# A change to a kernel

A Trainium2 kernel in Tile for eight cores. Each change is traced through the code before it is run; then its result is given, and at the end why.

## The inputs

From the reference program:

~~~python
kernel_name = 'mk_decoder_preln_d1_seqx_r8_ab15ef'
~~~

The reference program's inputs, by name, type and shape, before any split over the cores:

~~~text
x: bfloat16 [64, 64, 256]
ctx_512: bfloat16 [64, 64, 64]
L0_attn_Wq: bfloat16 [16, 256, 16]
L0_attn_bq: bfloat16 [16, 16]
L0_attn_Wk: bfloat16 [4, 256, 16]
L0_attn_bk: bfloat16 [4, 16]
L0_attn_Wv: bfloat16 [4, 256, 16]
L0_attn_bv: bfloat16 [4, 16]
L0_xattn_Wc: bfloat16 [256, 256]
L0_xattn_bc: bfloat16 [256]
L0_ffn_gate_weight: bfloat16 [64, 256]
L0_ffn_Wg: bfloat16 [64, 176, 256]
L0_ffn_Wu: bfloat16 [64, 176, 256]
L0_ffn_Wd: bfloat16 [64, 256, 176]
L0_ffn_Sg: bfloat16 [352, 256]
L0_ffn_Su: bfloat16 [352, 256]
L0_ffn_Sd: bfloat16 [256, 352]
~~~

## The kernel

This version passes the check below.

~~~python
import numpy as np
import ml_dtypes
import concourse.tile as tile
from concourse import bass, mybir
from concourse.libnrt import ArmIdentity, get_fabric
BF = mybir.dt.bfloat16
F32 = mybir.dt.float32
F16 = mybir.dt.float16
I32 = mybir.dt.int32
ALU = mybir.AluOpType
AF = mybir.ActivationFunctionType
AX = mybir.AxisListType
GROUPS = [list(range(8))]
NT = 4
WLOW = 150
SKEW = 12
NEG = -1.0e30
def input_shard_spec():
    c = ("core_a", "core_b", "hbm")
    return {
        "L0_ffn_Wg": (c, None, None),
        "L0_ffn_Wu": (c, None, None),
        "L0_ffn_Wd": (c, None, None),
    }
def enc(u):
    return np.where(u < 2048, u - 2048, u - 2047)
class Blob:
    def __init__(self):
        self.parts = []
        self.at = {}
        self.n = 0
    def add(self, name, arr):
        a = np.zeros((128, arr.shape[1]), np.float32)
        a[: arr.shape[0]] = arr
        self.parts.append(a)
        self.at[name] = (self.n, arr.shape[0], arr.shape[1])
        self.n += arr.shape[1]
    def array(self):
        return np.concatenate(self.parts, axis=1)
def make_blobs():
    p = np.arange(128)
    f0, b0, f1, h1 = Blob(), Blob(), Blob(), Blob()
    f0.add("ident_f", np.eye(128))
    gm = np.zeros((128, 4))
    gm[p, (p % 64) // 16] = 0.25
    f0.add("gmask", gm)
    vm = np.zeros((128, 2))
    vm[p, p // 64] = 1.0
    f0.add("vmask", vm)
    b0.add("idup", (p[:, None] % 64 == p[None, :] % 64).astype(np.float32))
    q = np.arange(64)
    mq = np.where(q[None, :] > q[:, None], NEG, 0.0)
    b0.add("maskq", np.tile(mq, (2, 1)))
    mk = np.where(q[:, None] > q[None, :], NEG, 0.0)
    b0.add("maskk", np.tile(mk, (2, 1)))
    sel = np.zeros((128, 2, 2, 128))
    for half in range(2):
        for m in range(2):
            for pp in range(2):
                for g2 in range(2):
                    sel[64 * half + m * 4 + 2 * pp + g2, m, pp, 64 * g2:64 * g2 + 64] = -1.0
    b0.add("sel", sel.reshape(128, 512))
    r32 = np.arange(32)
    j, e = r32 // 8, r32 % 8
    f1.add("lt", ((e[:, None] == e[None, :]) & (j[:, None] < j[None, :])).astype(np.float32))
    f1.add("ta", (e[:, None] == e[None, :]).astype(np.float32))
    f1.add("e8", (e[:, None] == np.arange(8)[None, :]).astype(np.float32))
    kk = np.arange(96)
    kch, ke = kk // 8, kk % 8
    f1.add("md", (ke[:, None] == np.arange(8)[None, :]).astype(np.float32))
    ma = np.zeros((96, 6))
    ma[kk, ke // 2] = 1.0
    ma[kk, 4 + ke // 4] = 1.0
    f1.add("ma", ma)
    f1.add("d8", np.tile(np.eye(8).reshape(1, 64), (128, 1)))
    sa = np.zeros((96, 2, 8, 128))
    for cl in range(8):
        c = kch * 8 + cl
        for i in range(96):
            if c[i] < 64:
                sa[i, 0, cl, 64 * (ke[i] % 2) + c[i]] = 1.0
            else:
                sa[i, 1, cl, 32 * (ke[i] % 4) + c[i] - 64] = 1.0
    h1.add("sa", sa.reshape(96, 2048))
    for h in range(2):
        ue = np.zeros((128, 8, 4, 4))
        for qq in range(4):
            for jj in range(4):
                n = 512 * (4 * h + jj) + 64 * (2 * qq + p // 64) + p % 64
                ue[:, :, qq, jj] = enc(n)[:, None]
        h1.add("uenc%d" % h, ue.reshape(128, 128))
    return f0, b0, f1, h1
def make_core_tables():
    p = np.arange(128)
    tid = np.zeros((8, 128, 4), np.float32)
    for r in range(8):
        for t in range(4):
            tid[r, :, t] = 512 * (2 * t + p // 64) + 64 * r + p % 64
    it = np.zeros((2, 8, 2, 128), np.float32)
    for h in range(2):
        for r in range(8):
            for t in range(2):
                it[h, r, t] = enc(512 * (4 * h + 2 * t + p // 64) + 64 * r + p % 64)
    return tid, it.reshape(2, 2048).astype(np.float16)
def kernel(tc: tile.TileContext, ins: dict, outs: list) -> None:
    nc = tc.nc
    out = outs[0]
    V, S, P, T, Y = nc.vector, nc.scalar, nc.gpsimd, nc.tensor, nc.sync
    pid = nc.sync.partition_id()
    from contextlib import ExitStack
    with ExitStack() as es:
        cp = es.enter_context(tc.tile_pool(name="cp", bufs=1))
        wk = es.enter_context(tc.tile_pool(name="wk", bufs=4))
        lt = es.enter_context(tc.tile_pool(name="lt", bufs=1))
        dr = es.enter_context(tc.tile_pool(name="dr", bufs=1, space=bass.MemoryType.DRAM))
        psA = es.enter_context(tc.tile_pool(name="psA", bufs=2, space=bass.MemoryType.PSUM))
        psB = es.enter_context(tc.tile_pool(name="psB", bufs=2, space=bass.MemoryType.PSUM))
        psC = es.enter_context(tc.tile_pool(name="psC", bufs=2, space=bass.MemoryType.PSUM))
        rw = es.enter_context(tc.tile_pool(name="rw", bufs=1))
        rx_cm = tc.tile_pool(name="rx", bufs=1)
        rx = rx_cm.__enter__()
        def pb(shape, dt=F32):
            return psB.tile(shape, dt, tag="b", name="pb")
        def pc(shape, dt=F32):
            return psC.tile(shape, dt, tag="c", name="pc")
        def pa(shape, dt=F32):
            return psA.tile(shape, dt, tag="a", name="pa")
        cs = {}
        def blob(name, b, dt, eng):
            npdt = {BF: ml_dtypes.bfloat16, F16: np.float16, F32: np.float32}[dt]
            t = cp.tile([128, b.n], dt, name="c_" + name)
            d = nc.inline_tensor(b.array().astype(npdt), name="k_" + name)
            eng.dma_start(out=t[:], in_=d[:])
            for k, (o, rows, n) in b.at.items():
                cs[k] = t[0:rows, o:o + n]
        f0, b0, f1, h1 = make_blobs()
        wq_b = cp.tile([128, 16, 2, 16], BF, name="wq_b")
        wk_b = cp.tile([128, 4, 2, 16], BF, name="wk_b")
        wv_b = cp.tile([128, 4, 2, 16], BF, name="wv_b")
        xt = cp.tile([128, NT, 256], BF, name="xt")
        cx = rw.tile([128, NT, 2, 64], BF, name="cx")
        cv = rw.tile([128, 8, 64], BF, name="cv")
        xv = ins["x"][:].rearrange("(t c r) s e -> c r s t e", r=8, c=2)
        cxv = ins["ctx_512"][:].rearrange("(t c r) s e -> c r s t e", r=8, c=2)
        cvv = ins["ctx_512"][:].rearrange("(b r) s e -> r s b e", r=8)
        blob("f0", f0, F32, S)
        Y.dma_start(out=xt[0:64, :, :], in_=xv[0, bass.ds(pid, 1)].rearrange("r s t e -> s (r t) e"))
        S.dma_start(out=wk_b[:], in_=ins["L0_attn_Wk"][:].rearrange("h (p k) d -> p h (k d)", k=2))
        Y.dma_start(out=xt[64:128, :, :], in_=xv[1, bass.ds(pid, 1)].rearrange("r s t e -> s (r t) e"))
        S.dma_start(out=wv_b[:], in_=ins["L0_attn_Wv"][:].rearrange("h (p k) d -> p h (k d)", k=2))
        S.dma_start(out=wq_b[:], in_=ins["L0_attn_Wq"][:].rearrange("h (p k) d -> p h (k d)", k=2))
        warm = cp.tile([128, 1], F32, name="warm")
        V.memset(warm[:], 0.0)
        S.activation(warm[:], warm[:], AF.Exp)
        bqk = cp.tile([128, 3], BF, name="bqk")
        bqv = ins["L0_attn_bq"][:].rearrange("(g m i) (d o) -> m i g d o", m=2, i=2, o=1)
        for m in range(2):
            for i in range(2):
                P.dma_start(out=bqk[64 * i:64 * i + 64, m:m + 1], in_=bqv[m, i])
        bkv = ins["L0_attn_bk"][:].rearrange("h (d o) -> (h d) o", o=1)
        for i in range(2):
            P.dma_start(out=bqk[64 * i:64 * i + 64, 2:3], in_=bkv)
        bvr = cp.tile([128, 64], BF, name="bvr")
        Y.dma_start(out=bvr[:], in_=ins["L0_attn_bv"][:].rearrange("(o h) d -> o (h d)", o=1).to_broadcast([128, 64]))
        blob("b0", b0, BF, Y)
        for c in range(2):
            Y.dma_start(out=cx[64 * c:64 * c + 64, :, 0, :], in_=cxv[c, bass.ds(pid, 1)].rearrange("r s t e -> s (r t) e"))
        for h in range(2):
            Y.dma_start(out=cv[64 * h:64 * h + 64, :, :], in_=cvv[bass.ds(pid, 1)].rearrange("r s b e -> s (r b) e"))
        wc_b = rw.tile([128, 2, 256], BF, name="wc_b")
        Y.dma_start(out=wc_b[:], in_=ins["L0_xattn_Wc"][:].rearrange("(a p) i -> p a i", p=128))
        bcr = cp.tile([1, 256], BF, name="bcr")
        Y.dma_start(out=bcr[:], in_=ins["L0_xattn_bc"][:].rearrange("(o h) -> o h", o=1))
        gt_b = cp.tile([64, 256], BF, name="gt_b")
        Y.dma_start(out=gt_b[:], in_=ins["L0_ffn_gate_weight"][:])
        sg_b = rw.tile([88, 2, 4, 256], BF, name="sg_b")
        Y.dma_start(out=sg_b[:, 0], in_=ins["L0_ffn_Sg"][:].rearrange("(a p) i -> p a i", p=88))
        Y.dma_start(out=sg_b[:, 1], in_=ins["L0_ffn_Su"][:].rearrange("(a p) i -> p a i", p=88))
        sd_b = rw.tile([128, 2, 352], BF, name="sd_b")
        Y.dma_start(out=sd_b[:], in_=ins["L0_ffn_Sd"][:].rearrange("(a p) i -> p a i", p=128))
        tidt, itt = make_core_tables()
        tid_d = nc.inline_tensor(tidt, name="k_tid")
        it_d = nc.inline_tensor(itt, name="k_it")
        wg_b = rx.tile([88, 2, 16, 256], BF, name="wg_b")
        wd_b = rx.tile([128, 16, 176], BF, name="wd_b")
        Y.dma_start(out=wg_b[:, 0], in_=ins["L0_ffn_Wg"][:].rearrange("e (a p) i -> p (e a) i", p=88))
        Y.dma_start(out=wg_b[:, 1], in_=ins["L0_ffn_Wu"][:].rearrange("e (a p) i -> p (e a) i", p=88))
        Y.dma_start(out=wd_b[:], in_=ins["L0_ffn_Wd"][:].rearrange("e (a p) i -> p (e a) i", p=128))
        blob("f1", f1, F32, Y)
        blob("h1", h1, F16, Y)
        tid = cp.tile([128, 4], F32, name="tid")
        Y.dma_start(out=tid[:], in_=tid_d[bass.ds(pid, 1), :, :].rearrange("r p t -> (r p) t"))
        it = cp.tile([128, 2048], F16, name="it")
        Y.dma_start(out=it[:], in_=it_d[0:1, :].to_broadcast([128, 2048]))
        idf = cs["ident_f"]
        idb = cp.tile([128, 128], BF, name="idb")
        idh = cp.tile([128, 128], F16, name="idh")
        ones = cp.tile([128, 128], BF, name="ones")
        mhalf = cp.tile([128, 1], F32, name="mhalf")
        V.memset(mhalf[:], -0.5)
        bias = cp.tile([128, 256], BF, name="bias")
        wq = cp.tile([128, 2, 256], BF, name="wq")
        wkv = cp.tile([128, 2, 192], BF, name="wkv")
        bqf = cp.tile([128, 2], F32, name="bqf")
        bkg = cp.tile([128, 4], F32, name="bkg")
        xb = cp.tile([128, NT, 256], F32, name="xb")
        mts = []
        for i in range(4):
            m_ = cp.tile([128, 128], F32, name=f"mt{i}")
            V.memset(m_[:], 0.0)
            mts.append(m_)
        V.memset(ones[:], 1.0)
        V.memset(bias[:], 0.0)
        for k in range(2):
            for dup in range(2):
                V.tensor_copy(wkv[:, k, 64 * dup:64 * dup + 64].rearrange("e (h d) -> e h d", d=16), wk_b[:, :, k, :])
            V.tensor_copy(wkv[:, k, 128:192].rearrange("e (h d) -> e h d", d=16), wv_b[:, :, k, :])
        V.tensor_copy(idb[:], idf)
        V.tensor_copy(idh[:], idf)
        for k in range(2):
            V.tensor_copy(wq[:, k, :].rearrange("e (i g d) -> e i g d", i=4, g=4), wq_b[:].rearrange("e (g i) k d -> e i k g d", i=4)[:, :, k])
        V.tensor_copy(bqf[:], bqk[:, 0:2])
        V.tensor_scalar(out=bkg[:], in0=cs["gmask"], scalar1=bqk[:, 2:3], scalar2=None, op0=ALU.mult)
        vb1 = cp.tile([128, 8, 2, 2, 17], F16, name="vb1")
        vb2 = cp.tile([128, 8, 2, 2, 17], F16, name="vb2")
        for vb in (vb1, vb2):
            P.tensor_copy(vb[:, :, :, :, 16], cs["vmask"].unsqueeze(1).unsqueeze(1).to_broadcast([128, 8, 2, 2]))
        kb2 = cp.tile([128, 8, 4, 64], F16, name="kb2")
        wcT = cp.tile([128, 2, 256], BF, name="wcT")
        gtT = cp.tile([128, 2, 64], F32, name="gtT")
        sgT = cp.tile([128, 2, 2, 352], BF, name="sgT")
        sdT = cp.tile([88, 4, 256], BF, name="sdT")
        def mask_k(dst, src, bk):
            for g in range(4):
                if bk:
                    S.activation(dst[:, :, g, :], src, AF.Identity, scale=cs["gmask"][:, g:g + 1], bias=bkg[:, g:g + 1])
                else:
                    S.activation(dst[:, :, g, :], src, AF.Copy, scale=cs["gmask"][:, g:g + 1])
        def setup_x():
            V.tensor_copy(bias[0:1, :], bcr[:])
        def add_bv(t):
            P.tensor_tensor(out=xb[:, t].rearrange("p (g i d) -> p g i d", g=4, i=4), in0=xt[:, t].rearrange("p (g i d) -> p g i d", g=4, i=4),
                            in1=bvr[:].rearrange("p (g d) -> p g d", g=4).unsqueeze(2).to_broadcast([128, 4, 4, 16]), op=ALU.add)
        def setup_cross():
            for t in range(NT):
                P.tensor_copy(cx[:, t, 1, :], cx[:, t, 0, :])
            for t in range(NT):
                pt = pb([128, 128], BF)
                T.transpose(pt[:], cx[:, t].rearrange("p a d -> p (a d)"), idb[:])
                mask_k(kb2[:, 2 * t:2 * t + 2], pt[:].rearrange("p (c k) -> p c k", c=2), False)
            for b in range(8):
                P.tensor_tensor(out=vb2[:, b, :, :, 0:16], in0=cv[:, b].rearrange("p (a g d) -> p a g d", a=2, g=2),
                                in1=cs["vmask"].unsqueeze(1).unsqueeze(3).to_broadcast([128, 2, 2, 16]), op=ALU.mult)
            for i in range(2):
                pt = pb([128, 256], BF)
                for o in range(2):
                    T.transpose(pt[:, 128 * o:128 * o + 128], wc_b[:, o, 128 * i:128 * i + 128], idb[:])
                S.copy(wcT[:, i, :], pt[:])
        def setup_router():
            pt = pb([128, 2, 64], BF)
            for i in range(2):
                T.transpose(pt[:, i, :], gt_b[:, 128 * i:128 * i + 128], idb[0:64, 0:64])
            S.copy(gtT[:], pt[:])
        def setup_shared():
            for gu in range(2):
                pt = pb([128, 2, 352], BF)
                for i in range(2):
                    for a in range(4):
                        T.transpose(pt[:, i, 88 * a:88 * a + 88], sg_b[:, gu, a, 128 * i:128 * i + 128], idb[0:88, 0:88])
                S.copy(sgT[:, gu], pt[:])
            pt = pb([88, 4, 256], BF)
            for a in range(4):
                for o in range(2):
                    T.transpose(pt[:, a, 128 * o:128 * o + 128], sd_b[:, o, 88 * a:88 * a + 88], idb[:])
            S.mul(sdT[:], pt[:], 0.5)
        mi = [0]
        def attn_core(qT, kb, vb, causal):
            sc = pa([128, 2, 2, 256])
            halves = [slice(64 * h, 64 * h + 64) for h in range(2)]
            if causal:
                for h, r in enumerate(halves):
                    T.matmul(sc[:, h].rearrange("p m (g k) -> p (m g) k", g=4), lhsT=cs["idup"][r, :], rhs=cs["maskq"][r, :].unsqueeze(1).to_broadcast([64, 8, 64]), start=True, stop=False, skip_group_check=True)
            for m in range(2):
                for h, r in enumerate(halves):
                    for c in range(2):
                        T.matmul(sc[64 * c:64 * c + 64, h, m, :], lhsT=qT[r, m, 64 * c:64 * c + 64], rhs=kb[r, c, :, :].rearrange("p g k -> p (g k)"),
                                 start=(not causal and m == 0), stop=True, skip_group_check=True)
            mt = mts[mi[0] % 4]
            mi[0] += 1
            V.tensor_reduce(out=mt[:].rearrange("p (h x) -> p h x", h=2)[:, :, 0:8],
                            in_=sc[:].rearrange("p h m (g k) -> p h (m g) k", g=4), axis=AX.X, op=ALU.max)
            yield
            mp = pb([128, 128])
            T.transpose(mp[:], mt[:], idf)
            mT = wk.tile([128, 128], BF, tag="mT", name="mT")
            S.copy(mT[:], mp[:])
            yield
            st = pa([128, 2, 2, 2, 2, 64])
            if causal:
                for h, r in enumerate(halves):
                    T.matmul(st[:, h].rearrange("p c a m q -> p (c a m) q"), lhsT=cs["idup"][r, :], rhs=cs["maskk"][r, :].unsqueeze(1).to_broadcast([64, 8, 64]), start=True, stop=False, skip_group_check=True)
            for pp in range(2):
                for m in range(2):
                    for h, r in enumerate(halves):
                        T.matmul(st[:, h, :, pp, m, :], lhsT=cs["sel"][r, (m * 2 + pp) * 128:(m * 2 + pp) * 128 + 128],
                                 rhs=mT[r, :].rearrange("p (c q) -> p c q", c=2), start=(not causal and pp == 0 and m == 0), stop=False, skip_group_check=True)
            for c in range(2):
                for pp in range(2):
                    for h, r in enumerate(halves):
                        T.matmul(st[:, h, c, pp], lhsT=kb[r, c, 2 * pp:2 * pp + 2, :].rearrange("p g k -> p (g k)"),
                                 rhs=qT[r, :, 64 * c:64 * c + 64], start=False, stop=True, skip_group_check=True)
            pT = wk.tile([128, 2, 2, 2, 2, 64], F16, tag="pT", name="pT", bufs=3)
            S.activation(pT[:], st[:], AF.Exp)
            yield
            o = pb([128, 2, 2, 2, 2, 17])
            for h in range(2):
                for pp in range(2):
                    for m in range(2):
                        for c in range(2):
                            T.matmul(o[64 * c:64 * c + 64, pp, :, m, h, :], lhsT=pT[:, h, c, pp, m, :],
                                     rhs=vb[:, c, pp].rearrange("p g d -> p (g d)"), start=True, stop=True, skip_group_check=True)
            ov = o[:].rearrange("p a g m h d -> p (a g m h) d")
            rs = wk.tile([128, 16], F32, tag="rs", name="rs")
            V.reciprocal(rs[:], ov[:, :, 16])
            on = wk.tile([128, 256], F32, tag="on", name="on", bufs=2)
            V.tensor_tensor(out=on[:].rearrange("p (h d) -> p h d", d=16), in0=ov[:, :, 0:16], in1=rs[:].unsqueeze(2).to_broadcast([128, 16, 16]), op=ALU.mult)
            return on
        def layernorm(x, out):
            st = wk.tile([128, 6], F32, tag="bst", name="bst")
            V.bn_stats(st[:], x)
            mv = wk.tile([128, 2], F32, tag="bmv", name="bmv")
            V.bn_aggr(mv[:], st[:])
            rstd = wk.tile([128, 1], F32, tag="rstd", name="rstd")
            V.tensor_scalar(out=rstd[:], in0=mv[:, 1:2], scalar1=1e-5, scalar2=None, op0=ALU.add)
            P.tensor_tensor(out=rstd[:], in0=rstd[:], in1=mhalf[:], op=ALU.pow)
            oa_, ia_ = out(x)
            V.tensor_scalar(out=oa_, in0=ia_, scalar1=mv[:, 0:1], scalar2=rstd[:], op0=ALU.subtract, op1=ALU.mult)
        def split(pt):
            hi = wk.tile([128, 2, 128], BF, tag="hi", name="hi")
            S.copy(hi[:], pt[:])
            lo = wk.tile([128, 2, 128], BF, tag="lo", name="lo")
            V.tensor_tensor(out=lo[:], in0=pt[:], in1=hi[:], op=ALU.subtract)
            return hi, lo
        x2 = cp.tile([128, NT, 256], F32, name="x2")
        acs = cp.tile([88, NT, 4, 128], BF, name="acs")
        h3b = cp.tile([128, NT, 256], BF, name="h3b")
        W = cp.tile([128, NT, 64], F32, name="W")
        WT = cp.tile([64, 8, 64], F32, name="WT")
        def attn_tile(t, first=False):
            xn = wk.tile([128, 256], F32, tag="xn", name="xn", bufs=3)
            layernorm(xt[:, t, :], lambda x: (xn[:], x))
            if first:
                setup_x()
            yield
            pt = pb([128, 2, 128])
            for k in range(2):
                T.transpose(pt[:, k, :], xn[:].rearrange("p (f k) -> p k f", k=2)[:, k, :], idf)
            xs = split(pt)
            yield
            add_bv(t)
            pq = pb([128, 512])
            for m in range(3):
                for k in range(2):
                    for x_ in range(2):
                        T.matmul(pq[:, 128 * m:128 * m + 128], lhsT=wq[:, k, 128 * m:128 * m + 128] if m < 2 else wkv[:, k, 0:128], rhs=xs[x_][:, k, :],
                                 start=(m == 0 and k == 0 and x_ == 0), stop=(k == 1 and x_ == 1), skip_group_check=True)
            for c in range(2):
                for k in range(2):
                    for x_ in range(2):
                        for d in range(2):
                            T.matmul(pq[64 * d:64 * d + 64, 384 + 64 * c:448 + 64 * c], lhsT=xs[x_][:, k, 64 * c:64 * c + 64], rhs=wkv[:, k, 128:192],
                                     start=False, stop=(k == 1 and x_ == 1), skip_group_check=True)
            qT = wk.tile([128, 2, 128], F16, tag="qT", name="qT")
            for m in range(2):
                S.activation(qT[:, m, :], pq[:, 128 * m:128 * m + 128], AF.Identity, bias=bqf[:, m:m + 1])
            kb = wk.tile([128, 2, 4, 64], F16, tag="kb", name="kb")
            mask_k(kb, pq[:, 256:384].rearrange("p (c k) -> p c k", c=2), True)
            for c in range(2):
                V.tensor_tensor(out=vb1[:, 2 * t + c, :, :, 0:16], in0=pq[:, 384 + 64 * c:448 + 64 * c].rearrange("p (a g d) -> p a g d", a=2, g=2),
                                in1=cs["vmask"].unsqueeze(1).unsqueeze(3).to_broadcast([128, 2, 2, 16]), op=ALU.mult)
            yield
            on = yield from attn_core(qT, kb, vb1[:, 2 * t:2 * t + 2], True)
            yield
            x1 = wk.tile([128, 256], F32, tag="x1", name="x1")
            P.tensor_tensor(out=x1[:], in0=on[:], in1=xb[:, t, :], op=ALU.add)
            if first:
                setup_cross()
            x2n = wk.tile([128, 256], F16, tag="x2n", name="x2n")
            layernorm(x1[:], lambda x: (x2n[:].rearrange("p (i g d) -> p g i d", i=4, g=4), x.rearrange("p (g i d) -> p g i d", i=4, g=4)))
            yield
            pt = pb([128, 2, 128], F16)
            for m in range(2):
                T.transpose(pt[:, m, :], x2n[:, 128 * m:128 * m + 128], idh[:])
            qT = wk.tile([128, 2, 128], F16, tag="qT", name="qT")
            S.copy(qT[:], pt[:])
            yield
            on = yield from attn_core(qT, kb2[:, 2 * t:2 * t + 2], vb2[:, 2 * t:2 * t + 2], False)
            yield
            pt = pb([128, 2, 128])
            for k in range(2):
                T.transpose(pt[:, k, :], on[:, 128 * k:128 * k + 128], idf)
            os = split(pt)
            yield
            px = pb([128, 256])
            T.matmul(px[:], lhsT=ones[:], rhs=bias[:], start=True, stop=False)
            for k in range(2):
                for x_ in range(2):
                    T.matmul(px[:], lhsT=os[x_][:, k, :], rhs=wcT[:, k, :], start=False, stop=(k == 1 and x_ == 1))
            V.tensor_tensor(out=x2[:, t, :], in0=px[:], in1=x1[:], op=ALU.add)
            yield
            if first:
                setup_router()
                setup_shared()
            h3 = wk.tile([128, 256], F32, tag="xn", name="h3", bufs=3)
            layernorm(x2[:, t, :], lambda x: (h3[:], x))
            P.tensor_copy(h3b[:, t, :], h3[:])
            yield
            pt = pb([128, 2, 128])
            for k in range(2):
                T.transpose(pt[:, k, :], h3[:, 128 * k:128 * k + 128], idf)
            h3T = wk.tile([128, 2, 128], F32, tag="h3T", name="h3T", bufs=3)
            S.copy(h3T[:], pt[:])
            h3Tb = wk.tile([128, 2, 128], BF, tag="h3Tb", name="h3Tb")
            S.copy(h3Tb[:], pt[:])
            yield
            pl = pb([128, 64])
            for k in range(2):
                T.matmul(pl[:], lhsT=h3T[:, k, :], rhs=gtT[:, k, :], start=(k == 0), stop=(k == 1))
            g8 = wk.tile([128, 8], F32, tag="g8", name="g8")
            V.tensor_reduce(out=g8[:], in_=pl[:].rearrange("p (g e) -> p g e", g=8), axis=AX.X, op=ALU.max)
            s8 = wk.tile([128, 8], F32, tag="s8", name="s8")
            V.max(s8[:], g8[:])
            nm = wk.tile([128, 1], F32, tag="nm", name="nm")
            V.tensor_scalar(out=nm[:], in0=s8[:, 0:1], scalar1=-1.0, scalar2=None, op0=ALU.mult)
            ex = wk.tile([128, 64], F32, tag="ex", name="ex")
            sm = wk.tile([128, 1], F32, tag="sm", name="sm")
            S.activation(ex[:], pl[:], AF.Exp, bias=nm[:], accum_out=sm[:])
            gmk = wk.tile([128, 8], F32, tag="gmk", name="gmk")
            V.tensor_scalar(out=gmk[:], in0=g8[:], scalar1=s8[:, 2:3], scalar2=None, op0=ALU.is_ge)
            tm = wk.tile([128, 64], F32, tag="tm", name="tm")
            V.tensor_tensor(out=tm[:].rearrange("p (g e) -> p g e", g=8), in0=ex[:].rearrange("p (g e) -> p g e", g=8),
                            in1=gmk[:].unsqueeze(2).to_broadcast([128, 8, 8]), op=ALU.mult)
            t8 = wk.tile([128, 8], F32, tag="t8", name="t8")
            V.max(t8[:], tm[:])
            rsm = wk.tile([128, 1], F32, tag="rsm", name="rsm")
            V.reciprocal(rsm[:], sm[:])
            w0 = wk.tile([128, 64], F32, tag="w0", name="w0")
            V.scalar_tensor_tensor(out=w0[:], in0=tm[:], scalar=t8[:, 5:6], in1=tm[:], op0=ALU.is_ge, op1=ALU.mult)
            V.tensor_scalar(out=W[:, t, :], in0=w0[:], scalar1=rsm[:], scalar2=None, op0=ALU.mult)
            yield
            pt = pb([64, 128])
            T.transpose(pt[:], W[:, t, :], idf)
            S.copy(WT[:, 2 * t:2 * t + 2, :], pt[:].rearrange("e (c s) -> e c s", c=2))
            yield
            pg, pu = pb([88, 4, 128]), pb([88, 4, 128])
            for gu, dst in ((0, pg), (1, pu)):
                for a in range(4):
                    for k in range(2):
                        T.matmul(dst[:, a, :], lhsT=sgT[:, gu, k, 88 * a:88 * a + 88], rhs=h3Tb[:, k, :], start=(k == 0), stop=(k == 1), skip_group_check=True)
            th = wk.tile([88, 4, 128], F32, tag="th", name="th", bufs=2)
            S.activation(th[:], pg[:], AF.Tanh, scale=0.5)
            V.scalar_tensor_tensor(out=th[:], in0=th[:], scalar=1.0, in1=pg[:], op0=ALU.add, op1=ALU.mult)
            V.tensor_tensor(out=acs[:, t], in0=th[:], in1=pu[:], op=ALU.mult)
        hbuf = dr.tile([4096, 256], BF, name="hbuf")
        wxs = [cp.tile([32, 8, 64], F32, name="wx%d" % h) for h in range(2)]
        def exchange(h):
            with tc.collective(replica_groups=GROUPS, shared_outs=[wxs[h][:]], sems=1) as cc:
                n = 0
                for jl in range(4):
                    n += cc.remote_dma_broadcast_einops(wxs[h][8 * jl:8 * jl + 8], WT[:, 4 * h + jl, :], remote_sem=cc.sems[0], rearrange="R (S e) s -> S e R s")
                cc.wait_inc(cc.sems[0], n, acquire=[wxs[h][:]])
            hv = hbuf[2048 * h:2048 * h + 2048, :]
            hj = hv.rearrange("(j r s) f -> j r s f", j=4, r=8)
            with tc.collective(replica_groups=GROUPS, shared_outs=[hv], sems=1) as cc:
                n = 0
                for jl in range(4):
                    c, t = jl % 2, 2 * h + jl // 2
                    n += cc.remote_dma_broadcast_einops(hj[jl], h3b[64 * c:64 * c + 64, t, :], remote_sem=cc.sems[0], repeat="R p f -> S R p f")
                cc.wait_inc(cc.sems[0], n, acquire=[hv])
        Ms, cums, rcs, pos_ = [], [], [], []
        st8 = cp.tile([32, 4], F32, name="st8")
        def positions(h):
            wxf = wxs[h][:].rearrange("p r s -> p (r s)")
            M = cp.tile([32, 512], F16, name="M%d" % h)
            rc = cp.tile([32, 1], F32, name="rc%d" % h)
            V.tensor_scalar(out=M[:], in0=wxf, scalar1=0.0, scalar2=0.0, op0=ALU.is_gt, op1=ALU.add, accum_out=rc[:])
            po = pb([32, 2])
            T.matmul(po[:, 0:1], lhsT=cs["lt"], rhs=rc[:], start=True, stop=(h == 0), skip_group_check=True)
            T.matmul(po[:, 1:2], lhsT=cs["ta"], rhs=rc[:], start=False, stop=(h == 0), skip_group_check=True)
            if h:
                T.matmul(po[:, 0:1], lhsT=cs["ta"], rhs=rcs[0][:], start=False, stop=True, skip_group_check=True)
                T.matmul(po[:, 1:2], lhsT=cs["ta"], rhs=rcs[0][:], start=False, stop=True, skip_group_check=True)
            bt = cp.tile([32, 2], F32, name="bt%d" % h)
            V.tensor_copy(bt[:], po[:])
            cum = cp.tile([32, 512], F32, name="cum%d" % h)
            V.tensor_tensor_scan(out=cum[:], data0=M[:], data1=M[:], initial=bt[:, 0:1], op0=ALU.add, op1=ALU.max)
            junk = wk.tile([32, 512], F32, tag="junk", name="junk", bufs=1)
            V.tensor_scalar(out=junk[:], in0=cum[:], scalar1=95.0, scalar2=0.0, op0=ALU.is_lt, op1=ALU.add, accum_out=st8[:, h:h + 1])
            junk = wk.tile([32, 512], F32, tag="junk", name="junk", bufs=1)
            V.tensor_scalar(out=junk[:], in0=cum[:], scalar1=bt[:, 1:2], scalar2=0.0, op0=ALU.is_lt, op1=ALU.add, accum_out=st8[:, 2 + h:3 + h])
            Ms.append(M)
            cums.append(cum)
            rcs.append(rc)
            pos_.append(bt)
        wgT = cp.tile([128, 8, 2, 2, 176], BF, name="wgT")
        wdT = cp.tile([88, 8, 2, 256], BF, name="wdT")
        def weights():
            for e in range(8):
                with tc.high_priority(offset=-WLOW):
                    pt = pc([128, 2, 2, 176], BF)
                    for gu in range(2):
                        for k in range(2):
                            for a in range(2):
                                T.transpose(pt[:, gu, k, 88 * a:88 * a + 88], wg_b[:, gu, 2 * e + a, 128 * k:128 * k + 128], idb[0:88, 0:88])
                    V.tensor_copy(wgT[:, e], pt[:])
                yield
                with tc.high_priority(offset=-WLOW):
                    pt = pc([88, 2, 256], BF)
                    for a in range(2):
                        for o in range(2):
                            T.transpose(pt[:, a, 128 * o:128 * o + 128], wd_b[:, 2 * e + o, 88 * a:88 * a + 88], idb[:])
                    S.mul(wdT[:, e], pt[:], 0.5)
                yield
        def silu(dst, pg, shape, tag):
            th = wk.tile(shape, F32, tag=tag, name=tag, bufs=2)
            S.activation(th[:], pg[:, 0], AF.Tanh, scale=0.5)
            V.scalar_tensor_tensor(out=th[:], in0=th[:], scalar=1.0, in1=pg[:, 0], op0=ALU.add, op1=ALU.mult)
            V.tensor_tensor(out=dst, in0=th[:], in1=pg[:, 1], op=ALU.mult)
        I16 = mybir.dt.int16
        def experts(h):
            wxf = wxs[h][:].rearrange("p r s -> p (r s)")
            sl = lt.tile([32, 512], F32, name="sl")
            V.scalar_tensor_tensor(out=sl[:], in0=cums[h][:], scalar=95.0, in1=Ms[h][:], op0=ALU.is_le, op1=ALU.mult)
            wm = lt.tile([32, 512], F32, name="wm")
            V.tensor_tensor(out=wm[:], in0=sl[:], in1=wxf, op=ALU.mult)
            V.tensor_tensor(out=sl[:], in0=sl[:], in1=cums[h][:], op=ALU.mult)
            ptt = pc([128, 2, 4, 32])
            for q in range(4):
                T.transpose(ptt[:, 0, q, :], sl[:, 128 * q:128 * q + 128], idf[0:32, 0:32])
                T.transpose(ptt[:, 1, q, :], wm[:, 128 * q:128 * q + 128], idf[0:32, 0:32])
            yield
            perm = [ptt[:, i].rearrange("p q (j e) -> p q j e", e=8) for i in range(2)]
            def eqj(t):
                return t.rearrange("p (e q j) -> p q j e", e=8, q=4)
            s1 = lt.tile([128, 128], F32, name="s1")
            V.tensor_copy(eqj(s1[:]), perm[0])
            w16 = lt.tile([128, 128], F16, name="w16")
            S.copy(eqj(w16[:]), perm[1])
            ch = lt.tile([128, 128], I16, name="ch")
            V.tensor_scalar(out=ch[:], in0=s1[:], scalar1=0.125, scalar2=-0.5625, op0=ALU.mult, op1=ALU.add)
            cl = lt.tile([128, 128], F16, name="cl")
            V.scalar_tensor_tensor(out=cl[:], in0=ch[:], scalar=-8.0, in1=s1[:], op0=ALU.mult, op1=ALU.add)
            oa = lt.tile([128, 12, 128], F16, name="oa")
            for c in range(12):
                V.tensor_scalar(out=oa[:, c, :], in0=ch[:], scalar1=float(c), scalar2=None, op0=ALU.is_equal)
            ob = lt.tile([128, 8, 128], F16, name="ob")
            for c in range(8):
                V.tensor_scalar(out=ob[:, c, :], in0=cl[:], scalar1=float(c + 1), scalar2=None, op0=ALU.is_equal)
            bv = lt.tile([128, 2, 8, 128], F16, name="bv")
            V.tensor_tensor(out=bv[:, 0], in0=ob[:], in1=cs["uenc%d" % h].unsqueeze(1).to_broadcast([128, 8, 128]), op=ALU.mult)
            V.tensor_tensor(out=bv[:, 1], in0=ob[:], in1=w16[:].unsqueeze(1).to_broadcast([128, 8, 128]), op=ALU.mult)
            yield
            plist = pc([96, 16, 8])
            oav = oa[:].rearrange("p c (e x) -> p (c e) x", e=8)
            bvv = bv[:].rearrange("p v c (e x) -> p (v c e) x", e=8)
            for i in range(16):
                T.matmul(plist[:].rearrange("p x e -> p (x e)"), lhsT=oav[:, :, i], rhs=bvv[:, :, i], start=(i == 0), stop=(i == 15))
            dl = lt.tile([96, 16, 8], F32, name="dl")
            V.tensor_tensor(out=dl[:], in0=plist[:], in1=cs["md"].unsqueeze(1).to_broadcast([96, 16, 8]), op=ALU.mult)
            dv = lt.tile([96, 16], F32, name="dv")
            V.tensor_reduce(out=dv[:], in_=dl[:], axis=AX.X, op=ALU.add)
            da = lt.tile([96, 6, 16], F16, name="da")
            V.tensor_tensor(out=da[:], in0=dv[:].unsqueeze(1).to_broadcast([96, 6, 16]), in1=cs["ma"].unsqueeze(2).to_broadcast([96, 6, 16]), op=ALU.mult)
            yield
            plo = pc([128, 6, 2])
            dav = da[:].rearrange("p a (v l) -> p a v l", v=2)
            sav = cs["sa"].rearrange("p (b l x) -> p b l x", b=2, l=8)
            for part, a0, a1 in ((0, 0, 4), (1, 4, 6)):
                for l in range(8):
                    T.matmul(plo[:, a0:a1, :], lhsT=sav[:, part, l, :], rhs=dav[:, a0:a1, :, l], start=(l == 0 and part == 0), stop=(l == 7), skip_group_check=True)
            tk = lt.tile([128, 6, 2], F32, name="tk")
            V.tensor_copy(tk[:], plo[:])
            ige = lt.tile([128, 6], F32, name="ige")
            V.tensor_scalar(out=ige[:], in0=tk[:, :, 0], scalar1=0.0, scalar2=None, op0=ALU.is_ge)
            idx = lt.tile([128, 6], I32, name="idx")
            V.scalar_tensor_tensor(out=idx[:], in0=tk[:, :, 0], scalar=2048.0, in1=ige[:], op0=ALU.add, op1=ALU.subtract)
            xe = lt.tile([128, 2, 8, 96], BF, name="xe")
            for a in range(6):
                gt = wk.tile([128, 256], BF, tag="gt", name="gt", bufs=6)
                P.indirect_dma_start(out=gt[:], out_offset=None, in_=hbuf[0:2048 * (h + 1), :], in_offset=bass.IndirectOffsetOnAxis(ap=idx[:, a:a + 1], axis=0))
                yield
                pt = pc([128, 2, 128], BF)
                for k in range(2):
                    T.transpose(pt[:, k, :], gt[:, 128 * k:128 * k + 128], idb[:])
                if a < 4:
                    V.tensor_copy(xe[:, :, 2 * a:2 * a + 2, 0:64], pt[:].rearrange("p k (e c) -> p k e c", e=2))
                else:
                    V.tensor_copy(xe[:, :, 4 * (a - 4):4 * (a - 4) + 4, 64:96], pt[:].rearrange("p k (e c) -> p k e c", e=4))
            ae = lt.tile([88, 8, 2, 96], BF, name="ae")
            for e in range(8):
                yield
                pg = pc([88, 2, 2, 96])
                for gu in range(2):
                    for a in range(2):
                        for k in range(2):
                            T.matmul(pg[:, gu, a, :], lhsT=wgT[:, e, gu, k, 88 * a:88 * a + 88], rhs=xe[:, k, e, :], start=(k == 0), stop=(k == 1), skip_group_check=True)
                silu(ae[:, e], pg, [88, 2, 96], "the")
            oe = lt.tile([128, 6, 256], BF, name="oe")
            for a in range(6):
                yield
                px = pc([128, 256])
                n_e, w0_, w1_, sz = (2, 0, 64, 64) if a < 4 else (4, 64, 96, 32)
                e0 = 2 * a if a < 4 else 4 * (a - 4)
                for i in range(n_e):
                    for m in range(2):
                        T.matmul(px[sz * i:sz * i + sz, :], lhsT=ae[:, e0 + i, m, w0_:w1_], rhs=wdT[:, e0 + i, m, :], start=(m == 0), stop=(m == 1), skip_group_check=True)
                S.copy(oe[:, a, :], px[:])
            for g in range(4):
                yield
                py = pa([128, 4, 256])
                for a in range(6):
                    oh = wk.tile([128, 512], F16, tag="oh", name="oh", bufs=8)
                    V.tensor_scalar(out=oh[:], in0=it[:, 512 * g:512 * g + 512], scalar1=tk[:, a, 0:1], scalar2=tk[:, a, 1:2], op0=ALU.is_equal, op1=ALU.mult)
                    for i in range(4):
                        T.matmul(py[:, i, :], lhsT=oh[:, 128 * i:128 * i + 128], rhs=oe[:, a, :],
                                 start=(a == 0 and i % 2 == 0), stop=(a == 5), skip_group_check=True)
                S.copy(ys[h][:, 2 * g:2 * g + 2, :].rearrange("p r x -> p (r x)"), py[:].rearrange("p a f -> p (a f)"))
        def run(gens):
            live = list(gens)
            while live:
                for g in list(live):
                    try:
                        next(g)
                    except StopIteration:
                        live.remove(g)
        def after(n, g):
            for _ in range(n):
                yield
            yield from g
        def first_half():
            a, b = attn_tile(0, first=True), attn_tile(1)
            live = [a, b]
            while live:
                for g in list(live):
                    try:
                        next(g)
                    except StopIteration:
                        live.remove(g)
                yield
        ys, yrs, rs_, la_ = [], [], [], []
        ones32 = cp.tile([32, 128], F32, name="ones32")
        P.memset(ones32[:], 1.0)
        fli = cp.tile([1, 1], I32, name="fli")
        def late_buffers():
            rx_cm.__exit__(None, None, None)
            la = es.enter_context(tc.tile_pool(name="la", bufs=1, reuse_waits="tile"))
            la_.append(la)
            ys.extend([la.tile([128, 8, 512], BF, name="y%d" % h) for h in range(2)])
            yrs.extend([cp.tile([128, 8, 512], BF, name="yr0"), la.tile([128, 8, 512], BF, name="yr1")])
            P.memset(ys[1][:], 0.0)
            res = dr.tile([8, NT, 128, 256], BF, name="res")
            rs_.append(res)
            for r in range(0, 8, 4):
                Y.dma_start(out=res[r:r + 4].rearrange("r t p f -> p (r t) f"), in_=ys[1][:].rearrange("p r (t f) -> p (r t) f", t=2))
        def half_a():
            yield from first_half()
            exchange(0)
            yield
            positions(0)
            flag_a()
            yield
            late_buffers()
            yield from experts(0)
        def flag_a():
            fl = cp.tile([32, 1], F32, name="fl")
            V.tensor_scalar(out=fl[:], in0=pos_[0][:, 1:2], scalar1=95.0, scalar2=None, op0=ALU.is_lt)
            pf = pb([1, 1])
            T.matmul(pf[:], lhsT=fl[:], rhs=ones32[:, 0:1], start=True, stop=True)
            V.tensor_copy(fli[:], pf[:])
        run([half_a(), after(SKEW, attn_tile(2)), after(SKEW, attn_tile(3)), after(5, weights())])
        exchange(1)
        positions(1)
        p8 = pb([8, 4])
        T.matmul(p8[:, 0:1], lhsT=cs["e8"], rhs=rcs[1][:], start=True, stop=True, skip_group_check=True)
        T.matmul(p8[:, 1:3], lhsT=cs["e8"], rhs=st8[:, 2:4], start=False, stop=True, skip_group_check=True)
        l8 = cp.tile([8, 4], F32, name="l8")
        V.tensor_copy(l8[:, 0:3], p8[:, 0:3])
        V.tensor_scalar(out=l8[:, 0:1], in0=l8[:, 0:1], scalar1=0.0, scalar2=None, op0=ALU.is_gt)
        V.scalar_tensor_tensor(out=l8[:, 3:4], in0=l8[:, 2:3], scalar=2048.0, in1=l8[:, 1:2], op0=ALU.add, op1=ALU.subtract)
        i95 = cp.tile([8, 1], I32, name="i95")
        V.scalar_tensor_tensor(out=i95[:], in0=l8[:, 3:4], scalar=l8[:, 0:1], in1=l8[:, 1:2], op0=ALU.mult, op1=ALU.add)
        g95 = cp.tile([8, 256], BF, name="g95")
        P.indirect_dma_start(out=g95[:], out_offset=None, in_=hbuf[:, :], in_offset=bass.IndirectOffsetOnAxis(ap=i95[:, 0:1], axis=0))
        c95 = cp.tile([32, 2, 8], F32, name="c95")
        for h in range(2):
            V.tensor_scalar(out=c95[:, h, :], in0=cs["e8"], scalar1=st8[:, h:h + 1], scalar2=None, op0=ALU.mult)
        pth = pb([128, 8])
        for h in range(2):
            T.matmul(pth[:], lhsT=ones32[:], rhs=c95[:, h, :], start=(h == 0), stop=(h == 1))
        thr = cp.tile([128, 8], F32, name="thr")
        V.tensor_copy(thr[:], pth[:])
        thra = cp.tile([128, 8, 8], F32, name="thra")
        with tc.collective(replica_groups=GROUPS, shared_outs=[thra[:]], sems=1) as cc:
            n = cc.remote_dma_broadcast_einops(thra[:], thr[:], remote_sem=cc.sems[0], repeat="R p f -> S p R f")
            cc.wait_inc(cc.sems[0], n, acquire=[thra[:]])
        def send(h):
            with tc.collective(replica_groups=GROUPS, shared_outs=[yrs[h][:]], sems=1) as cc:
                n = cc.remote_dma_broadcast_einops(yrs[h][:], ys[h][:], remote_sem=cc.sems[0], rearrange="R p S f -> S p R f")
                cc.wait_inc(cc.sems[0], n, acquire=[yrs[h][:]])
        send(0)
        x95 = cp.tile([128, 2, 8], BF, name="x95")
        pt = pb([128, 2, 8], BF)
        for k in range(2):
            T.transpose(pt[:, k, :], g95[:, 128 * k:128 * k + 128], idb[0:8, 0:8])
        V.tensor_copy(x95[:], pt[:])
        pg = pb([88, 2, 2, 8])
        for e in range(8):
            for gu in range(2):
                for a in range(2):
                    for k in range(2):
                        T.matmul(pg[:, gu, a, e:e + 1], lhsT=wgT[:, e, gu, k, 88 * a:88 * a + 88], rhs=x95[:, k, e:e + 1], start=(k == 0 and e == 0 and gu == 0 and a == 0), stop=(k == 1), skip_group_check=True)
        a95 = cp.tile([88, 2, 8], F32, name="a95")
        silu(a95[:], pg, [88, 2, 8], "th95")
        ad = cp.tile([88, 2, 8, 8], BF, name="ad")
        V.tensor_tensor(out=ad[:], in0=a95[:].unsqueeze(3).to_broadcast([88, 2, 8, 8]),
                        in1=cs["d8"][0:88].rearrange("p (a b) -> p a b", a=8).unsqueeze(1).to_broadcast([88, 2, 8, 8]), op=ALU.mult)
        px = pb([8, 256])
        for e in range(8):
            for m in range(2):
                T.matmul(px[:], lhsT=ad[:, m, e, :], rhs=wdT[:, e, m, :], start=(e == 0 and m == 0), stop=(e == 7 and m == 1))
        oe95 = cp.tile([8, 256], BF, name="oe95")
        S.copy(oe95[:], px[:])
        o95 = cp.tile([64, 256], BF, name="o95")
        with tc.collective(replica_groups=GROUPS, shared_outs=[o95[:]], sems=1) as cc:
            n = cc.remote_dma_broadcast_einops(o95[:], oe95[:], remote_sem=cc.sems[0], repeat="R p f -> S (R p) f")
            cc.wait_inc(cc.sems[0], n, acquire=[o95[:]])
        flag = nc.values_load(fli[0:1, 0:1], min_val=0, max_val=32)
        with tc.If(flag > 0):
            Y.dma_start(out=it[:], in_=it_d[1:2, :].to_broadcast([128, 2048]))
            run([experts(1)])
        send(1)
        wov = cp.tile([128, NT, 64], F32, name="wov")
        pw = pb([64, 512])
        for t in range(NT):
            V.scalar_tensor_tensor(out=wov[:, t, :], in0=thra[:].rearrange("p r e -> p (r e)"), scalar=tid[:, t:t + 1],
                                   in1=W[:, t, :], op0=ALU.is_lt, op1=ALU.mult)
            T.transpose(pw[:, 128 * t:128 * t + 128], wov[:, t, :], idf)
        wovT = cp.tile([64, 512], F16, name="wovT")
        S.copy(wovT[:], pw[:])
        py = pa([128, NT, 256])
        for t in range(NT):
            for a in range(4):
                T.matmul(py[:, t, :], lhsT=acs[:, t, a, :], rhs=sdT[:, a, :], start=(a == 0 and t % 2 == 0), stop=False, skip_group_check=True)
        for h in range(2):
            for r in range(8):
                T.matmul(py[:, 2 * h:2 * h + 2, :].rearrange("p t f -> p (t f)"), lhsT=idb[:], rhs=yrs[h][:, r, :], start=False, stop=False, skip_group_check=True)
        for t in range(NT):
            T.matmul(py[:, t, :], lhsT=wovT[:, 128 * t:128 * t + 128], rhs=o95[:], start=False, stop=True, skip_group_check=True)
        fo = la_[0].tile([128, NT, 256], BF, name="fo")
        for t in range(NT):
            V.tensor_tensor(out=fo[:, t, :], in0=py[:, t, :], in1=x2[:, t, :], op=ALU.add)
        res = rs_[0]
        place = {ArmIdentity(k, n=128).logical: ArmIdentity(k, n=128).pa for k in range(128)}
        def mask(a, b):
            return get_fabric().get_dma_mask(a.rid, int(a.se_id), b.rid, int(b.se_id))
        with tc.collective(replica_groups=GROUPS, shared_outs=[res[:]], sems=1) as cc:
            for arm in tc.SwitchCoreId([mybir.EngineType.Pool], n=128):
                lr = arm.logical % 8
                b0_ = arm.logical - lr
                dst = place[b0_]
                cc.remote_dma(res[lr].rearrange("t p f -> p t f"), fo[:], remote_sem=cc.sems[0],
                              pid=dst.pnc, routing_id=dst.rid, dma_engine_mask=mask(arm.pa, dst))
                if lr == 0:
                    tot = sum(bin(mask(place[b0_ + k], dst)).count("1") for k in range(8))
                    cc.wait_inc(cc.sems[0], tot, acquire=[res[:]])
        ov = out[:].rearrange("(t c r) s e -> t r c (s e)", r=8, c=2)
        rv = res[:].rearrange("r t (c s) f -> t r c (s f)", c=2)
        for t in range(NT):
            (Y if t % 2 else S).dma_start(out=ov[t], in_=rv[t])
~~~

## The check

Each version is built for the chip and then run in the instruction-level simulator with its race detector on. The run must end, and the outputs must be finite and agree with the reference within bounds. A version can fail by a data race, a semaphore race, a deadlock, NaN or inf, wrong values, a read of memory that it has not written, or a refusal by the build. The simulator fills memory that was never written with NaN and refuses most reads of bytes that still belong to an earlier tile. Tile gives a tile its slot at its first write; tiles of one tag take their slots in the order in which the code first writes them, while other ready work may be reordered; a deadlock over slots is found when the kernel is built.

## Change 1, to the kernel above

~~~diff
--- before.py
+++ after.py
@@ -13,7 +13,7 @@
 GROUPS = [list(range(8))]
 NT = 4
 WLOW = 150
-SKEW = 12
+SKEW = 0
 NEG = -1.0e30
 def input_shard_spec():
     c = ("core_a", "core_b", "hbm")
@@ -309,7 +309,7 @@
                     for h, r in enumerate(halves):
                         T.matmul(st[:, h, c, pp], lhsT=kb[r, c, 2 * pp:2 * pp + 2, :].rearrange("p g k -> p (g k)"),
                                  rhs=qT[r, :, 64 * c:64 * c + 64], start=False, stop=True, skip_group_check=True)
-            pT = wk.tile([128, 2, 2, 2, 2, 64], F16, tag="pT", name="pT", bufs=3)
+            pT = wk.tile([128, 2, 2, 2, 2, 64], F16, tag="pT", name="pT")
             S.activation(pT[:], st[:], AF.Exp)
             yield
             o = pb([128, 2, 2, 2, 2, 17])
@@ -322,7 +322,7 @@
             ov = o[:].rearrange("p a g m h d -> p (a g m h) d")
             rs = wk.tile([128, 16], F32, tag="rs", name="rs")
             V.reciprocal(rs[:], ov[:, :, 16])
-            on = wk.tile([128, 256], F32, tag="on", name="on", bufs=2)
+            on = wk.tile([128, 256], F32, tag="on", name="on")
             V.tensor_tensor(out=on[:].rearrange("p (h d) -> p h d", d=16), in0=ov[:, :, 0:16], in1=rs[:].unsqueeze(2).to_broadcast([128, 16, 16]), op=ALU.mult)
             return on
         def layernorm(x, out):
@@ -347,7 +347,7 @@
         W = cp.tile([128, NT, 64], F32, name="W")
         WT = cp.tile([64, 8, 64], F32, name="WT")
         def attn_tile(t, first=False):
-            xn = wk.tile([128, 256], F32, tag="xn", name="xn", bufs=3)
+            xn = wk.tile([128, 256], F32, tag="xn", name="xn", bufs=4)
             layernorm(xt[:, t, :], lambda x: (xn[:], x))
             if first:
                 setup_x()
@@ -411,14 +411,14 @@
             if first:
                 setup_router()
                 setup_shared()
-            h3 = wk.tile([128, 256], F32, tag="xn", name="h3", bufs=3)
+            h3 = wk.tile([128, 256], F32, tag="xn", name="h3", bufs=4)
             layernorm(x2[:, t, :], lambda x: (h3[:], x))
             P.tensor_copy(h3b[:, t, :], h3[:])
             yield
             pt = pb([128, 2, 128])
             for k in range(2):
                 T.transpose(pt[:, k, :], h3[:, 128 * k:128 * k + 128], idf)
-            h3T = wk.tile([128, 2, 128], F32, tag="h3T", name="h3T", bufs=3)
+            h3T = wk.tile([128, 2, 128], F32, tag="h3T", name="h3T", bufs=4)
             S.copy(h3T[:], pt[:])
             h3Tb = wk.tile([128, 2, 128], BF, tag="h3Tb", name="h3Tb")
             S.copy(h3Tb[:], pt[:])
@@ -457,7 +457,7 @@
                 for a in range(4):
                     for k in range(2):
                         T.matmul(dst[:, a, :], lhsT=sgT[:, gu, k, 88 * a:88 * a + 88], rhs=h3Tb[:, k, :], start=(k == 0), stop=(k == 1), skip_group_check=True)
-            th = wk.tile([88, 4, 128], F32, tag="th", name="th", bufs=2)
+            th = wk.tile([88, 4, 128], F32, tag="th", name="th", bufs=3)
             S.activation(th[:], pg[:], AF.Tanh, scale=0.5)
             V.scalar_tensor_tensor(out=th[:], in0=th[:], scalar=1.0, in1=pg[:], op0=ALU.add, op1=ALU.mult)
             V.tensor_tensor(out=acs[:, t], in0=th[:], in1=pu[:], op=ALU.mult)
@@ -550,13 +550,13 @@
             V.tensor_scalar(out=ch[:], in0=s1[:], scalar1=0.125, scalar2=-0.5625, op0=ALU.mult, op1=ALU.add)
             cl = lt.tile([128, 128], F16, name="cl")
             V.scalar_tensor_tensor(out=cl[:], in0=ch[:], scalar=-8.0, in1=s1[:], op0=ALU.mult, op1=ALU.add)
-            oa = lt.tile([128, 12, 128], F16, name="oa")
+            oa = lt.tile([128, 12, 128], F16, tag="m0", name="oa")
             for c in range(12):
                 V.tensor_scalar(out=oa[:, c, :], in0=ch[:], scalar1=float(c), scalar2=None, op0=ALU.is_equal)
-            ob = lt.tile([128, 8, 128], F16, name="ob")
+            ob = lt.tile([128, 8, 128], F16, tag="m2", name="ob")
             for c in range(8):
                 V.tensor_scalar(out=ob[:, c, :], in0=cl[:], scalar1=float(c + 1), scalar2=None, op0=ALU.is_equal)
-            bv = lt.tile([128, 2, 8, 128], F16, name="bv")
+            bv = lt.tile([128, 2, 8, 128], F16, tag="m1", name="bv")
             V.tensor_tensor(out=bv[:, 0], in0=ob[:], in1=cs["uenc%d" % h].unsqueeze(1).to_broadcast([128, 8, 128]), op=ALU.mult)
             V.tensor_tensor(out=bv[:, 1], in0=ob[:], in1=w16[:].unsqueeze(1).to_broadcast([128, 8, 128]), op=ALU.mult)
             yield
@@ -584,7 +584,7 @@
             V.tensor_scalar(out=ige[:], in0=tk[:, :, 0], scalar1=0.0, scalar2=None, op0=ALU.is_ge)
             idx = lt.tile([128, 6], I32, name="idx")
             V.scalar_tensor_tensor(out=idx[:], in0=tk[:, :, 0], scalar=2048.0, in1=ige[:], op0=ALU.add, op1=ALU.subtract)
-            xe = lt.tile([128, 2, 8, 96], BF, name="xe")
+            xe = lt.tile([128, 2, 8, 96], BF, tag="m0", name="xe")
             for a in range(6):
                 gt = wk.tile([128, 256], BF, tag="gt", name="gt", bufs=6)
                 P.indirect_dma_start(out=gt[:], out_offset=None, in_=hbuf[0:2048 * (h + 1), :], in_offset=bass.IndirectOffsetOnAxis(ap=idx[:, a:a + 1], axis=0))
@@ -596,7 +596,7 @@
                     V.tensor_copy(xe[:, :, 2 * a:2 * a + 2, 0:64], pt[:].rearrange("p k (e c) -> p k e c", e=2))
                 else:
                     V.tensor_copy(xe[:, :, 4 * (a - 4):4 * (a - 4) + 4, 64:96], pt[:].rearrange("p k (e c) -> p k e c", e=4))
-            ae = lt.tile([88, 8, 2, 96], BF, name="ae")
+            ae = lt.tile([88, 8, 2, 96], BF, tag="m1", name="ae")
             for e in range(8):
                 yield
                 pg = pc([88, 2, 2, 96])
@@ -605,7 +605,7 @@
                         for k in range(2):
                             T.matmul(pg[:, gu, a, :], lhsT=wgT[:, e, gu, k, 88 * a:88 * a + 88], rhs=xe[:, k, e, :], start=(k == 0), stop=(k == 1), skip_group_check=True)
                 silu(ae[:, e], pg, [88, 2, 96], "the")
-            oe = lt.tile([128, 6, 256], BF, name="oe")
+            oe = lt.tile([128, 6, 256], BF, tag="m2", name="oe")
             for a in range(6):
                 yield
                 px = pc([128, 256])
~~~

### Trace

1. Hunks in order.
 - `SKEW = 0`: `attn_tile(2)` and `attn_tile(3)` start in round 0 instead of round 12.
 - `pT` goes from 3 slots to the pool default of 4.
 - `on` goes from 2 slots to 4.
 - `xn` goes from 3 to 4, and `h3`, which shares tag "xn", likewise.
 - `h3T` goes from 3 to 4.
 - `th` in `attn_tile` goes from 2 to 3.
 - In `experts`, `oa` and `xe` share tag "m0", `bv` and `ae` share "m1", and `ob` and `oe` share "m2", all in `lt` with `bufs=1`.

2. `after(0, g)`: `for _ in range(0)` yields nothing and `yield from g` starts at once. Round 0 is then `half_a` (steps a and b of tiles 0 and 1), tile 2, tile 3, and `after(5, weights())` idling. Code order within each round is tile 0, 1, 2, 3.

3. Does tile 2 or 3 read anything that tile 0 has not yet written in code order?
 - `bias` is written by `setup_x` in tile 0's first step and read in step 15.
 - `kb2`, `vb2` and `wcT` come from `setup_cross` in tile 0's step 8. Tile 2 reads `kb2` in step 10, `vb2` in step 13 and `wcT` in step 15.
 - `gtT`, `sgT` and `sdT` are written in tile 0's step 16, and tile 2 reads `gtT` in step 18 and `sgT` in step 20.
 - `vb1[..., 16]` is written before `run` begins.
 
 Every writer precedes its readers, so dependency tracking sees true read-after-write edges.

4. Step count of a tile. Yields follow `xn`, the split, `kb`, three inside `attn_core`, one after `on`, `x2n`, `qT`, three inside the second core, one after `on`, the split, `x2`, `h3`, `h3T`, `W` and `WT`: 19 yields, with the twentieth call ending the generator. Tiles 0 to 3 all end in round 19. `half_a` emits `exchange(0)` in round 20, `positions(0)` in round 21 and `late_buffers()` in round 22.

5. Can `rx` close while weights still read `wg_b` or `wd_b`? `weights` has 16 steps, in rounds 5 to 20. The last, `S.mul(wdT[:, e]...)` for e=7, is in round 20, two rounds before `rx_cm.__exit__`. `half_a`'s rounds do not depend on SKEW, so this ordering is untouched.

6. `exchange(0)` against tile 2: earlier, `WT[:, 4:6]` and `h3b[:, 2]` could be written after `exchange(0)` was emitted. Now all writes to `WT` and `h3b` come before both exchanges in code, leaving only reads afterwards. That removes a write-after-read case and adds none.

7. `mts`: `mt = mts[mi[0] % 4]`. Causal calls take 0, 1, 2, 3 in tile order, and cross calls take 0 to 3 again. Tile 0's cross reduce into mt0 follows the causal `T.transpose(mp[:], mt[:], idf)` by several steps, a tracked dependency. Columns outside 0:8 and 64:72 stay zero from the memset.

8. Slot cycles with four tiles in lockstep. Tag by tag:
 - `qT` has 4 slots: tiles 0 to 3 take them in step 3, and the step 9 tiles need releases given by the `st` matmuls in step 6. Each needs only earlier code.
 - `kb`, `mT`, `hi`, `lo`, `x1`, `x2n`, `h3Tb` have 4 slots and at most one live per tile. For `x1`, life spans steps 8 to 15, so four are live at once, exactly 4.
 - `pT` is written in step 6 and read in step 7: four live, four slots.
 - `on` is written in step 7 and read in step 8 (and again in steps 13 to 14): four live, four slots.
 - `xn` and `h3T` likewise fit 4.
 
 No live count exceeds its slots.

9. Is `th` with 3 slots and four tiles a cycle? `th` for tile 3 waits for tile 0's `V.tensor_tensor(out=acs[:, t], ...)`, which reads th0 and pu0. pu0 comes earlier in tag "b" than pg3, so that op never waits on tile 3. No `th` lives across a yield. The suspicion ends there.

10. PSUM: `pb` has 2 slots and is now shared by four chains. Each `pb` tile is filled and evacuated inside one step: `pt` by `split`, `pq` by `qT`/`kb`/`vb1`, `mp` by `mT`, `o` by `on`. The only pair held together is `pg, pu`, which takes both slots and drains through `th` and `acs`. `pg1` then waits for pg0's release, earlier code only. `psA`: sc0, sc1, sc2, sc3, then st0 onwards; sc2 waits for sc0's `V.tensor_reduce`, which asks for nothing from `psA`. sc0's successor st0 needs `mT`, which needs `pb`; the `pb` tiles ahead of `mp0` are the step 3 `pq` tiles, whose drains need `qT` and `kb` slots that are free on the first pass. No cross-tag cycle between `psA` and `psB` appears. Banks stay 4+2+2 = 8.

11. `m0`: `oa` is read by the sixteen `plist` matmuls through `oav`. `xe` is first written after a gather indexed by `idx`, which derives from `plo`, `da`, `dv` and `plist`. So every reader of `oa` precedes `xe` by data dependence. `oa` is not read later. Sizes: 12·128·2 = 3072 bytes and 2·8·96·2 = 3072 bytes.

12. `m1`: `bv` is last read by the same `plist` matmuls, and `ae` is first written by `silu` after `xe`. Sizes are 4096 and 3072, so the slot is 4096. `ae` uses 88 partitions, all written before its matmuls read `ae[:, e0 + i, m, w0_:w1_]` over 88 rows.

13. `m2`: `ob` is read only by the two `bv` products. `oe` is first written after `ae`. Slot max(2048, 3072). First-write order across tags is oa, ob, bv, xe, ae, oe, and each slot's former holder is dead before its successor needs it. The one subtle spot, `bv` being read while `xe` is being awaited, holds no shared tag.

14. Second use, `experts(1)` inside `tc.If(flag > 0)`: `oa` takes m0 after `xe` of half 0, last read by the `pg` matmuls; `ob` takes m2 after `oe`, last read by the final `py` matmuls of g=3; `bv` takes m1 after `ae`. All these readers are emitted before the block. Turnover inside the block also happens for `oh` (24 tiles over 8 slots), so reuse within an `If` is not new in kind. Are the new contents complete? `xe` columns 0:64 come from a=0..3 and 64:96 from a=4,5, over all eight experts; `oe` is written on all 128 partitions for each a.

15. Space. Added in `wk`: `pT` 1024·2 = 2048, `on` 2·1024 = 2048, `xn` 1024, `h3T` 1024, `th` 512·4 = 2048: 8192 bytes. Saved in `lt`: 3072 (m0) + 3072 (m1) + 2048 (m2) = 8192 bytes. The sum per partition is unchanged, so the allocation that fitted still fits, both with `rx` and with `la`.

16. Operands: no engine, dtype or memory changes. The shared slots hold fp16 and bf16 tiles, both 2-byte. Arithmetic is unchanged, so values match the earlier version.

17. Weighing: no fault was found. The riskiest new access is the first write of `xe` into the bytes of `oa`; the line that closes it is the `plist` matmul loop, whose result reaches `idx` and so the gather. The remaining risk is the scheduler's slot order under four interleaved chains, where every wait traced points to earlier code. The forecast is a pass.

Verdict before the run: it passes the check (chance of passing: 90 in 100).

### Result

The version passed the check.

## Why change 1 passed

A near version deadlocked:

~~~text
concourse.bass_interp.DeadlockException: Deadlock detected!
Tile pb_1078 (needed by I-1079, InstMatmult from kernel.py::401) is waiting for a slot of tag 'b' of pool 'psB' (bufs=2); all of that tag's slots are held by pb_1030, pb_1051.
Tile on_1049 (needed by I-1050, InstTensorTensor from kernel.py::326) is waiting for a slot of tag 'on' (without tag= or offset=, a tile's tag is its name) of pool 'wk' (bufs=2); all of that tag's slots are held by on_1007, on_1028.
If the tiles on a line above must be live at the same time, raise bufs= for their tag or give some of them another tag.
[cut]
~~~

From that version to this one (the hunks that bear on the fault; 9 others are left out):

~~~diff
--- before.py
+++ after.py
@@ -323,5 +323,5 @@
             rs = wk.tile([128, 16], F32, tag="rs", name="rs")
             V.reciprocal(rs[:], ov[:, :, 16])
-            on = wk.tile([128, 256], F32, tag="on", name="on", bufs=2)
+            on = wk.tile([128, 256], F32, tag="on", name="on")
             V.tensor_tensor(out=on[:].rearrange("p (h d) -> p h d", d=16), in0=ov[:, :, 0:16], in1=rs[:].unsqueeze(2).to_broadcast([128, 16, 16]), op=ALU.mult)
             return on
~~~

The easiest place to break was `on` after cross attention. With `SKEW = 0` all four tiles reach that step in the same round. Each evacuates `o`, a tile of tag "b" (two slots), into `on`. That `on` is released only by the next step's transposes, `T.transpose(pt[:, k, :], on[:, 128 * k:128 * k + 128], idf)`, whose `pt` also needs a "b" slot.

The near version kept `bufs=2`, and its message fits that loop. `on_1007` and `on_1028` (likely tiles 0 and 1) held both slots, so `on_1049` waited. `pb_1030` and `pb_1051` (likely `o` of tiles 2 and 3) could not be evacuated and held tag "b". `pb_1078`, the `pt` that would free the first `on`, waited for them.

Without `bufs=2`, `on` takes four slots from `wk`, one per tile, so every `o` drains before any `pt` is needed. Three would also break the loop by this count; that was not run. The causal `on` is freed by the Pool add into `x1`, with no PSUM slot.

In the earlier kernel `SKEW = 12` kept tiles 2 and 3 six steps short of their first (causal) `on`, and twelve short of the cross one, in the round in which tiles 0 and 1 wrote their cross `on`. The deciding rule, from the check's text and the message: tiles of one tag take slots in code order, and a tile that waits for a release must not keep held the slots which that release needs.

On a chip. No chip run of this version is shown, and a pass in the simulator leaves that open.

The trace in hindsight. Step 8 decided it, by "four live, four slots" for `on`. It did not follow the tie between `on` and tag "b", though step 10 lists "`o` by `on`"; the near version's message shows that tie is the one that closes the loop.

Step 6 is false in "removes a write-after-read case": `exchange(0)` reads `WT` slices 0 to 3 and `h3b` tiles 0 and 1, while tile 2 writes `WT[:, 4:6]` and `h3b[:, 2]`, so the bytes never overlapped.

The byte sums recount to 8192 added and 8192 saved. The pass settles the doubt about slot order under four interleaved chains and the reuse of m0, m1 and m2 in `experts(0)`; whether the arm with `experts(1)` ran is not shown. No step rested on left-out lines.

To carry over. When a stagger between generators is removed, count for each tag the tiles live at once, and check whether freeing one needs a slot of another tag held by tiles that wait for the first.
